# A change to a kernel

A Trainium2 kernel in Tile for eight cores. Each change is traced through the code before it is run; then its result is given, and at the end why.

## The inputs

From the reference program:

~~~python
kernel_name = 'mk_flamingo_gated_d1_seqx_r2_54b98f'
~~~

The reference program's inputs, by name, type and shape, before any split over the cores:

~~~text
x: bfloat16 [32, 256, 512]
ctx_1024: bfloat16 [32, 256, 512]
g_xattn: bfloat16 [1]
g_ffn: bfloat16 [1]
L0_xattn_Wq: bfloat16 [512, 512]
L0_xattn_bq: bfloat16 [512]
L0_xattn_Wk: bfloat16 [512, 512]
L0_xattn_bk: bfloat16 [512]
L0_xattn_Wv: bfloat16 [512, 512]
L0_xattn_bv: bfloat16 [512]
L0_xattn_Wo: bfloat16 [512, 512]
L0_xattn_bo: bfloat16 [512]
L0_ffn_clip_x: bfloat16 [1]
L0_ffn_clip_down: bfloat16 [1]
L0_ffn_w_gate: bfloat16 [1408, 512]
L0_ffn_w_up: bfloat16 [1408, 512]
L0_ffn_w_down: bfloat16 [512, 1408]
~~~

## The kernel

This version passes the check below.

~~~python
from contextlib import ExitStack
import ml_dtypes
import numpy as np
import concourse.bass as bass
from concourse import mybir
from concourse.replica_groups import get_dma_mask_from_physical, logical_to_physical_core_id
F32 = mybir.dt.float32
BF16 = mybir.dt.bfloat16
AF = mybir.ActivationFunctionType
ALU = mybir.AluOpType
AX = mybir.AxisListType
ENG = mybir.EngineType
MAGIC = 12582912.0
LN_SAFE = 35.0
GROUPS = [list(range(8))]
ALL = ("core_a", "core_b", "hbm")
WG, WU, WL, WD, SC, SDB, BLOB = 0, 512, 1024, 1408, 2112, 2120, 2248
def input_shard_spec():
    return {
        "x": (ALL, None, None),
        "ctx_1024": (ALL, None, None),
        "L0_ffn_w_gate": (ALL, None),
        "L0_ffn_w_up": (ALL, None),
        "L0_ffn_w_down": (ALL, None),
    }
def _const_table():
    t = np.zeros((128, 128 + 128 + 6), np.float32)
    t[:, :128] = np.eye(128)
    for q in range(96):
        for r in range(8):
            t[q, 128 + r * 16 + q % 16] = 1.0
        t[q, 256 + q // 16] = 1.0
    return t
def kernel(tc, ins, outs):
    nc = tc.nc
    out = outs[0][:, :, :]
    ins = {k: a[tuple(slice(None) for _ in a.shape)] for k, a in ins.items()}
    es = ExitStack()
    with es:
        _body(tc, nc, ins, out, es)
def _body(tc, nc, ins, out, es):
    es.enter_context(tc.manual_schedule(engines={ENG.PE, ENG.Activation, ENG.DVE, ENG.Pool}))
    x_d = ins["x"].rearrange("b s d -> (b s) d")
    c_d = ins["ctx_1024"].rearrange("b s d -> (b s) d")
    es.enter_context(nc.allow_non_contiguous_dma("small bias loads"))
    es.enter_context(nc.allow_low_precision("bf16 matmul operands"))
    cst = es.enter_context(tc.tile_pool(name="cst", bufs=1))
    small = es.enter_context(tc.tile_pool(name="small", bufs=2))
    wk = es.enter_context(tc.tile_pool(name="wk", bufs=2))
    ps_mm = es.enter_context(tc.tile_pool(name="ps_mm", bufs=2, space=bass.MemoryType.PSUM))
    ps_s = es.enter_context(tc.tile_pool(name="ps_s", bufs=2, space=bass.MemoryType.PSUM))
    ps_o = es.enter_context(tc.tile_pool(name="ps_o", bufs=2, space=bass.MemoryType.PSUM))
    ident_b = cst.tile([128, 128], BF16, name="ident_b")
    tab = cst.tile([128, 262], F32, name="tab")
    ident_d = nc.inline_tensor(np.eye(128, dtype=ml_dtypes.bfloat16), name="ident_d")
    tab_d = nc.inline_tensor(_const_table(), name="tab_d")
    ident_f = tab[:, 0:128]
    jmask = tab[:, 128:256]
    gmask = tab[:, 256:262]
    ones_b = cst.tile([128, 32], BF16, name="ones_b")
    ones_row = cst.tile([1, 128], F32, name="ones_row")
    eps_c = cst.tile([128, 1], F32, name="eps_c")
    magic_c = cst.tile([128, 1], F32, name="magic_c")
    every = cst.tile([128, 8, BLOB], BF16, name="every")
    wleft = cst.tile([128, 2, 3, 4, 128], BF16, name="wleft")
    x2 = cst.tile([128, 8, 512], F32, name="x2")
    sgs = cst.tile([128, 2, 11], F32, name="sgs")
    gates = cst.tile([128, 4], F32, name="gates")
    hbuf = cst.tile([128, 11, 1024], BF16, name="hbuf")
    hmx = cst.tile([128, 23], F32, name="hmx")
    ymx = cst.tile([128, 8], F32, name="ymx")
    qT = cst.tile([128, 4, 1024], BF16, name="qT")
    acc = wk.tile([128, 256], F32, name="acc", tag="f", bufs=3)
    nc.gpsimd.memset(acc[:], 0.0)
    ph1 = ExitStack()
    p1 = ph1.enter_context(tc.tile_pool(name="p1", bufs=1))
    ld = ph1.enter_context(tc.tile_pool(name="ld", bufs=2))
    pp = ph1.enter_context(tc.tile_pool(name="pp", bufs=2))
    raw = ph1.enter_context(tc.tile_pool(name="raw", bufs=4))
    def raw_tile(name):
        return raw.tile([128, 4, 512], BF16, name=name, tag="raw")
    xv = x_d.rearrange("(t p) d -> p t d", p=128)
    x_h = [raw_tile("x0"), raw_tile("x1")]
    cT = p1.tile([128, 4, 1024], BF16, name="cT", tag="t0")
    xT = p1.tile([128, 4, 1024], BF16, name="xT", tag="t1")
    wT = {n: p1.tile([128, 4, 512], BF16, name=f"T_{n}") for n in ("Wk", "Wq", "Wv", "Wo")}
    def load_w(n, r0, r1):
        nc.sync.dma_start_transpose(wT[n][:, :, r0:r1], ins["L0_xattn_" + n][r0:r1, :])
    def load_c(r0, r1):
        nc.sync.dma_start_transpose(cT[:, :, r0:r1], c_d[r0:r1, :])
    nc.scalar.dma_start(x_h[0][:, 0:2], xv[:, 0:2])
    nc.scalar.dma_start(x_h[0][:, 2:4], xv[:, 2:4])
    nc.gpsimd.dma_start(ident_b[:], ident_d[:, :])
    bias = {}
    for n in ("bk", "bq"):
        bias[n] = cst.tile([128, 4], BF16, name=f"sb_{n}")
        nc.gpsimd.dma_start(bias[n][:], ins["L0_xattn_" + n].rearrange("(t p) -> p t", p=128))
    load_w("Wk", 0, 128)
    load_c(0, 256)
    load_w("Wq", 0, 128)
    load_c(256, 512)
    nc.sync.dma_start(x_h[1][:], xv[:, 4:8])
    load_w("Wv", 0, 512)
    load_w("Wk", 128, 512)
    load_w("Wq", 128, 512)
    tgbo = p1.tile([128, 512], F32, name="tgbo")
    for n in ("bv", "bo"):
        bias[n] = tgbo if n == "bo" else cst.tile([128, 512], BF16, name=f"sb_{n}")
        nc.gpsimd.dma_start(bias[n][:], ins["L0_xattn_" + n].unsqueeze(0).broadcast_to([128, 512]))
    gsrc = cst.tile([128, 4], BF16, name="gsrc")
    for k, n in enumerate(("g_xattn", "g_ffn", "L0_ffn_clip_x", "L0_ffn_clip_down")):
        nc.gpsimd.dma_start(gsrc[:, k : k + 1], ins[n].unsqueeze(0).broadcast_to([128, 1]))
    wg_sb = p1.tile([128, 512], BF16, name="wg_sb")
    wu_sb = p1.tile([128, 512], BF16, name="wu_sb")
    wl_sb = p1.tile([96, 512], BF16, name="wl_sb")
    wd_sb = p1.tile([64, 1408], BF16, name="wd_sb")
    nc.sync.dma_start(wg_sb[:], ins["L0_ffn_w_gate"][0:128, :])
    nc.sync.dma_start(wu_sb[:], ins["L0_ffn_w_up"][0:128, :])
    nc.sync.dma_start(wl_sb[0:48, :], ins["L0_ffn_w_gate"][128:176, :])
    nc.sync.dma_start(wl_sb[48:96, :], ins["L0_ffn_w_up"][128:176, :])
    nc.sync.dma_start(wd_sb[:], ins["L0_ffn_w_down"][:, :])
    load_c(512, 1024)
    load_w("Wo", 0, 512)
    nc.sync.dma_start(tab[:], tab_d[:, :])
    nc.scalar.preload_act_table_set("natural_log_exp_and_others")
    warm_in = cst.tile([128, 256], BF16, name="warm_in")
    nc.vector.memset(warm_in[:], 0.0)
    nc.vector.memset(eps_c[:], 1e-5)
    ln256 = cst.tile([128, 1], F32, name="ln256")
    nc.vector.memset(ln256[:], -float(np.log(256.0)))
    def keep_warm(n, cols=256):
        ps = ps_s.tile([128, 512], F32, name="warm", tag="s")
        for _ in range(n):
            nc.tensor.matmul(ps[:, 0:cols], warm_in[:, 0:128], warm_in[:, 0:cols], start=True, stop=True)
    nc.vector.memset(ones_b[:], 1.0)
    nc.vector.memset(ones_row[:], 1.0)
    nc.vector.memset(magic_c[:], MAGIC)
    tgx, tgf, clx, cld = (gates[:, k : k + 1] for k in range(4))
    def make_gates():
        gf = small.tile([128, 4], F32, name="gf")
        nc.scalar.activation(gf[:, 0:2], gsrc[:, 0:2], AF.Exp, scale=2.0)
        nc.scalar.activation(gf[:, 2:4], gsrc[:, 2:4], AF.Exp, scale=-1.0)
        nc.vector.tensor_scalar(gf[:], gf[:], 1.0, None, ALU.add)
        gr = small.tile([128, 4], F32, name="gr")
        nc.vector.reciprocal(gr[:], gf[:])
        nc.vector.tensor_scalar(gates[:, 0:2], gr[:, 0:2], -2.0, 1.0, ALU.mult, ALU.add)
        nc.vector.tensor_scalar(gates[:, 2:4], gr[:, 2:4], 1.0 / 127.0, None, ALU.mult)
        nc.gpsimd.tensor_scalar(tgbo[:], tgbo[:], tgx, None, ALU.mult)
    ident_s = cst.tile([128, 128], F32, name="ident_s")
    def scaled_identity(clip):
        nc.vector.tensor_scalar(ident_s[:], ident_f, clip, None, ALU.mult)
    def residual(b):
        for t in (2 * b, 2 * b + 1):
            nc.gpsimd.tensor_tensor(x2[:, t, :], x_h[t // 4][:, t % 4, :], tgbo[:], ALU.add)
    def ln_stats(src, nt, tag):
        st = small.tile([128, nt, 6], F32, name="st" + tag)
        mv = small.tile([128, nt, 2], F32, name="mv" + tag)
        for t in range(nt):
            nc.vector.bn_stats(st[:, t, :], src[:, t, :])
        for t in range(nt):
            nc.vector.bn_aggr(mv[:, t, :], st[:, t, :])
        return mv
    def ln_rstd(mv, nt, tag):
        lnv = small.tile([128, nt], F32, name="lnv" + tag)
        rs = small.tile([128, nt], F32, name="rs" + tag)
        nc.scalar.activation(lnv[:], mv[:, :, 1], AF.Ln, bias=eps_c[:])
        nc.scalar.activation(rs[:], lnv[:], AF.Exp, scale=-0.5)
        return rs
    def ln_shift(mv, rs, nt, tag):
        nb = small.tile([128, nt], F32, name="nb" + tag)
        nc.vector.scalar_tensor_tensor(nb[:], mv[:, :, 0], -1.0, rs[:], ALU.mult, ALU.mult)
        return nb
    kT = p1.tile([128, 4, 1024], BF16, name="kT")
    v = p1.tile([128, 8, 512], BF16, name="v")
    def evac(eng, dst, ps):
        if eng == "v":
            nc.vector.tensor_copy(dst, ps)
        else:
            nc.scalar.copy(dst, ps)
    xns = {}
    lns = {}
    def s1(b):
        lns[b] = ln_stats(x_h[b // 2][:, 2 * (b % 2) : 2 * (b % 2) + 2], 2, "1")
    def s2(b):
        lns["r", b] = ln_rstd(lns[b], 2, "1")
    def s3(b):
        src = x_h[b // 2][:, 2 * (b % 2) : 2 * (b % 2) + 2]
        mv, rs = lns[b], lns["r", b]
        xn = ld.tile([128, 2, 512], BF16, name="xn")
        for t in range(2):
            nc.vector.tensor_scalar(
                xn[:, t, :], src[:, t, :], mv[:, t, 0:1], rs[:, t : t + 1], ALU.subtract, ALU.mult
            )
        xns[b] = xn
        if b >= 2:
            for t in range(2):
                o = b * 256 + t * 128
                nc.sync.dma_start_transpose(xT[:, :, o : o + 128], xn[:, t, :])
    def xtr(b, eng):
        ps = ps_mm.tile([128, 4, 256], BF16, name="tp", tag="mm")
        for dt in range(4):
            for t in range(2):
                nc.tensor.transpose(
                    ps[:, dt, 128 * t : 128 * t + 128], xns[b][:, t, dt * 128 : dt * 128 + 128], ident_b[:]
                )
        evac(eng, xT[:, :, b * 256 : b * 256 + 256], ps[:])
    def proj(n, src, dst, b, et, tok0, ntok, eng):
        ps = ps_mm.tile([128, ntok], F32, name="pj", tag="mm")
        for dt in range(4):
            nc.tensor.matmul(
                ps[:], wT[n][:, dt, et * 128 : et * 128 + 128], src[:, dt, tok0 : tok0 + ntok],
                start=dt == 0, stop=dt == 3,
            )
        dv = dst[:, et, tok0 : tok0 + ntok]
        if eng == "v":
            nc.vector.tensor_scalar(dv, ps[:], b[:, et : et + 1], None, ALU.add)
        else:
            nc.scalar.activation(dv, ps[:], AF.Identity, bias=b[:, et : et + 1])
    def proj_k(et, tok0, ntok=512, eng="v"):
        proj("Wk", cT, kT, bias["bk"], et, tok0, ntok, eng)
    def proj_q(et, tok0, ntok=512, eng="v"):
        proj("Wq", xT, qT, bias["bq"], et, tok0, ntok, eng)
    def proj_v(t):
        ps = ps_mm.tile([128, 512], F32, name="pv", tag="mm")
        for dt in range(4):
            nc.tensor.matmul(
                ps[:], cT[:, dt, t * 128 : t * 128 + 128], wT["Wv"][:, dt, :], start=dt == 0, stop=dt == 3,
            )
        nc.vector.tensor_tensor(v[:, t, :], ps[:], bias["bv"][:], ALU.add)
    SCALE = 1.0 / float(np.sqrt(32.0))
    pts, oTs = {}, {}
    def scores(u, jp, mT=None):
        b, et = units[u]
        q0 = b * 256
        s = ps_s.tile([128, 2, 2, 256], F32, name="s")
        for kt in range(2):
            for j in range(2):
                r = 32 * (2 * jp + j)
                nc.tensor.matmul(
                    s[:, j, kt, :],
                    kT[r : r + 32, et, q0 + kt * 128 : q0 + kt * 128 + 128],
                    qT[r : r + 32, et, q0 : q0 + 256],
                    start=True, stop=mT is None, tile_position=(r, 0),
                )
                if mT is not None:
                    h = 2 * jp + j
                    nc.tensor.matmul(
                        s[:, j, kt, :], ident_f[0:4, h : h + 1].broadcast_to([4, 128]), mT[:], start=False, stop=True,
                    )
        pt = pp.tile([128, 2, 2, 256], BF16, name="pt", bufs=4)
        nc.scalar.activation(pt[:], s[:], AF.Exp, scale=SCALE)
        pts[u, jp] = pt
    def weighted(u):
        b, et = units[u]
        if et == 0:
            oTs[b] = pp.tile([128, 4, 256], BF16, name="oT", bufs=2)
        o = ps_o.tile([128, 2, 256], F32, name="o")
        for part in range(2):
            for kt in range(2):
                for j in range(4):
                    h = et * 4 + j
                    lhs = v[:, 2 * b + kt, h * 32 : h * 32 + 32] if part == 0 else ones_b[:]
                    nc.tensor.matmul(
                        o[32 * j : 32 * j + 32, part, :], lhs, pts[u, j // 2][:, j % 2, kt, :],
                        start=kt == 0, stop=kt == 1, tile_position=(0, 32 * j),
                    )
        return o
    rrs = {}
    def inverse(u, o):
        rl = pp.tile([128, 256], F32, name="rl", bufs=2)
        rr = pp.tile([128, 256], F32, name="rr", bufs=2)
        nc.scalar.activation(rl[:], o[:, 1, :], AF.Ln, scale=1.0 / 256.0)
        nc.scalar.activation(rr[:], rl[:], AF.Exp, scale=-1.0, bias=ln256[:])
        rrs[u] = rr
        return rl
    def watch(rl):
        sq = wk.tile([128, 256], F32, name="sq", tag="f", bufs=3)
        nc.gpsimd.tensor_tensor(sq[:], rl[:], rl[:], ALU.mult)
        nc.gpsimd.tensor_tensor(acc[:], acc[:], sq[:], ALU.add)
    def normalise(u, o):
        b, et = units[u]
        nc.vector.tensor_tensor(oTs[b][:, et, :], o[:, 0, :], rrs[u][:], ALU.mult)
    ys = [None] * 4
    po = {}
    def wo_mm(t, e0, e1):
        if e0 == 0:
            po[t] = ps_mm.tile([128, 512], F32, name="po", tag="mm")
        oT = oTs[t // 2]
        for et in range(e0, e1):
            nc.tensor.matmul(
                po[t][:], oT[:, et, (t % 2) * 128 : (t % 2) * 128 + 128], wT["Wo"][:, et, :],
                start=et == 0, stop=et == 3,
            )
    def wo_add(t):
        nc.vector.scalar_tensor_tensor(x2[:, t, :], po[t][:], tgx, x2[:, t, :], ALU.mult, ALU.add)
    def wo(t):
        wo_mm(t, 0, 4)
        wo_add(t)
    def t1(b):
        lns["2", b] = ln_stats(x2[:, 2 * b : 2 * b + 2], 2, "2")
    def t2(b):
        rs = ln_rstd(lns["2", b], 2, "2")
        nb = ln_shift(lns["2", b], rs, 2, "2")
        if ys[b] is None:
            ys[b] = raw.tile([128, 2, 512], F32, name="y", tag="raw")
        for k in range(2):
            nc.gpsimd.tensor_scalar(
                ys[b][:, k, :], x2[:, 2 * b + k, :], rs[:, k : k + 1], nb[:, k : k + 1], ALU.mult, ALU.add
            )
    yT = [None, None]
    yps = {}
    def ytr(t):
        if yT[t // 4] is None:
            yT[t // 4] = p1.tile([128, 4, 512], F32, name="yT", tag=f"t{t // 4}")
        ps = ps_mm.tile([128, 4, 128], F32, name="ytp", tag="mm")
        for ht in range(4):
            nc.tensor.transpose(ps[:, ht, :], ys[t // 2][:, t % 2, ht * 128 : ht * 128 + 128], ident_f)
        yps[t] = ps
    def ytr_evac(t, eng):
        evac(eng, yT[t // 4][:, :, (t % 4) * 128 : (t % 4) * 128 + 128], yps[t][:])
    def y0(t):
        return lambda: (ytr(t), ytr_evac(t, "v"))
    def t4(b):
        for k in range(2):
            y_max(2 * b + k)
    def y_max(t):
        nc.vector.tensor_reduce(
            ymx[:, t : t + 1], ys[t // 2][:, t % 2, :], AX.X, ALU.max, apply_absolute_value=True
        )
    units = [(b, et) for et in range(4) for b in range(2)] + [(b, et) for b in (2, 3) for et in range(4)]
    fw, scales_end, scales, left = ffn_weights(tc, nc, ps_mm, p1, small, wk, every, wleft, sgs, wg_sb, wu_sb, wl_sb, wd_sb,
                             ident_f, jmask, gmask)
    def k0(et):
        return lambda: proj_k(et, 0)
    def q0(et):
        return lambda: proj_q(et, 0)
    def k1(et):
        return lambda: proj_k(et, 512)
    def q1(et):
        return lambda: proj_q(et, 512)
    def vv(t):
        return lambda: proj_v(t)
    def w(t):
        return lambda: wo(t)
    def c(f, b):
        return lambda: f(b)
    plan = [
        ([], [k0(1), q0(1), vv(2)], [c(s3, 2), make_gates]),
        ([vv(3)], [k0(2), q0(2)], [c(s3, 3), fw[0]]),
        ([], [k0(3), q0(3)], [fw[1], fw[2]]),
        ([], [vv(4), vv(5)], [fw[3], fw[4]]),
        ([], [k1(0), vv(6)], [fw[5], fw[6], c(residual, 0)]),
        ([], [k1(1), q1(0)], [fw[7]]),
        ([], [q1(1), k1(2)], [fw[8], c(residual, 1)]),
        ([], [w(0), w(1)], [fw[9]]),
        ([], [q1(2), k1(3), q1(3)], [c(scaled_identity, clx)]),
        ([], [w(2), w(3)], [c(t1, 0), c(residual, 2)]),
        ([], [vv(7)], [c(t2, 0), c(t1, 1)]),
        ([], [], [c(t4, 0), c(t2, 1), c(residual, 3)]),
        ([], [w(4), w(5)], [c(t1, 2)]),
        ([], [y0(0)], [c(t2, 2), c(t4, 1)]),
        ([], [y0(1)], [c(t4, 2)]),
        ([], [], []),
    ]
    keep_warm(2 * 10)
    s1(0)
    s2(0)
    proj_k(0, 0, 256, "s")
    s3(0)
    xtr(0, "s")
    s1(1)
    keep_warm(4)
    proj_q(0, 0, 256, "v")
    s2(1)
    s3(1)
    keep_warm(3)
    scores(0, 0)
    scores(0, 1)
    xtr(1, "v")
    proj_k(0, 256, 256)
    s1(2)
    proj_q(0, 256, 256)
    s2(2)
    proj_v(0)
    scores(1, 0)
    scores(1, 1)
    s1(3)
    proj_v(1)
    s2(3)
    nu = len(units)
    for i in range(nu):
        before, behind, other = plan[i]
        if 0 < i < nu - 1:
            scores(i + 1, 0)
            scores(i + 1, 1)
        for f in before:
            f()
        o = weighted(i)
        rl = inverse(i, o)
        for f in behind:
            f()
        normalise(i, o)
        watch(rl)
        for f in other:
            f()
    for t in (6, 7):
        wo_mm(t, 0, 3)
    ys[3] = raw.tile([128, 2, 512], F32, name="y", tag="raw")
    for t in (6, 7):
        wo_mm(t, 3, 4)
    wo_add(6)
    lns[6] = ln_stats(x2[:, 6:7], 1, "36")
    wo_add(7)
    rs6 = ln_rstd(lns[6], 1, "36")
    nb6 = ln_shift(lns[6], rs6, 1, "36")
    nc.gpsimd.tensor_scalar(ys[3][:, 0, :], x2[:, 6, :], rs6[:], nb6[:], ALU.mult, ALU.add)
    lns[7] = ln_stats(x2[:, 7:8], 1, "37")
    rs7 = ln_rstd(lns[7], 1, "37")
    y_max(6)
    nc.vector.tensor_scalar(ys[3][:, 1, :], x2[:, 7, :], lns[7][:, 0, 0:1], rs7[:], ALU.subtract, ALU.mult)
    y_max(7)
    for t in (2, 3):
        ytr(t)
        ytr_evac(t, "s")
    def late_y():
        pl = scales()
        scales_end(pl)
        for t in (4, 5):
            ytr(t)
            ytr_evac(t, "s")
    def max_of(dst, cols, ident, tag):
        m = small.tile([128, 1], F32, name="m" + tag)
        nc.vector.tensor_reduce(m[:], cols, AX.X, ALU.max)
        pt = ps_mm.tile([1, 128], F32, name="mt" + tag, tag="mm")
        nc.tensor.matmul(pt[:], m[:], ident, start=True, stop=True)
        nc.vector.tensor_reduce(dst, pt[:], AX.X, ALU.max)
    def allreduce_max(mine, tag, meanwhile):
        got = cst.tile([1, 8], F32, name="got" + tag)
        with tc.collective(replica_groups=GROUPS, shared_outs=[got[:]], sems=1) as cc:
            inc = cc.remote_dma_broadcast_einops(got[:], mine[:], remote_sem=cc.sems[0], repeat="R p f -> S p (R f)")
            cc.wait_inc(cc.sems[0], inc, acquire=[got[:]])
        meanwhile()
        g = small.tile([1, 2], F32, name="g" + tag)
        nc.vector.tensor_reduce(g[:, 0:1], got[:], AX.X, ALU.max)
        nc.vector.reciprocal(g[:, 1:2], g[:, 0:1])
        pb = ps_o.tile([128, 2], F32, name="pb" + tag, tag="o")
        nc.tensor.matmul(pb[:], ones_row[:], g[:], start=True, stop=True)
        both = cst.tile([128, 2], F32, name="sc" + tag)
        nc.vector.tensor_copy(both[:], pb[:])
        return both[:, 0:1], both[:, 1:2]
    lim = small.tile([1, 1], F32, name="lim")
    flag = cst.tile([1, 1], mybir.dt.int32, name="flag")
    max_of(lim[:], acc[:], ident_f, "l")
    nc.vector.tensor_scalar(flag[:], lim[:], LN_SAFE * LN_SAFE, None, ALU.is_le)
    mine_x = cst.tile([1, 1], F32, name="minex")
    max_of(mine_x[:], ymx[:], ident_s[:], "x")
    def row_max(u):
        b, et = units[u]
        q0 = b * 256
        nm = small.tile([128, 2, 4], F32, name="nm")
        for qt in range(2):
            for jp in range(2):
                ps = ps_s.tile([128, 2, 512], F32, name="sn", tag="s")
                for jj in range(2):
                    r = 32 * (2 * jp + jj)
                    nc.tensor.matmul(
                        ps[:, jj, 0:256], qT[r : r + 32, et, q0 + qt * 128 : q0 + qt * 128 + 128],
                        kT[r : r + 32, et, q0 : q0 + 256], start=True, stop=True, tile_position=(r, 0),
                    )
                nc.vector.tensor_reduce(nm[:, qt, 2 * jp : 2 * jp + 2], ps[:, :, 0:256], AX.X, ALU.max)
        pm = ps_mm.tile([4, 256], F32, name="pm", tag="mm")
        for qt in range(2):
            nc.tensor.matmul(pm[:, qt * 128 : qt * 128 + 128], nm[:, qt, :], ident_f, start=True, stop=True)
        mT = pp.tile([4, 256], F32, name="mT", tag="rl")
        nc.vector.tensor_scalar(mT[:], pm[:], -1.0, None, ALU.mult)
        return mT
    def guarded():
        for b in range(4):
            for u in [k for k in range(len(units)) if units[k][0] == b]:
                mT = row_max(u)
                scores(u, 0, mT)
                scores(u, 1, mT)
                o = weighted(u)
                inverse(u, o)
                normalise(u, o)
            xr = ld.tile([128, 2, 512], BF16, name="xr", tag="xn")
            nc.scalar.dma_start(xr[:], xv[:, 2 * b : 2 * b + 2])
            for k in range(2):
                nc.gpsimd.tensor_tensor(x2[:, 2 * b + k, :], xr[:, k, :], tgbo[:], ALU.add)
                wo(2 * b + k)
            t1(b)
            t2(b)
            t4(b)
        for t in range(4):
            ytr(t)
            ytr_evac(t, "s")
        max_of(mine_x[:], ymx[:], ident_s[:], "x")
    ok = nc.values_load(
        flag[0:1, 0:1], engines=[ENG.PE, ENG.Activation, ENG.DVE, ENG.Pool, ENG.SP], min_val=0, max_val=1
    )
    with tc.If(ok == 0, preferred_fallthrough_block=False):
        guarded()
    nc.scalar.preload_act_table_set("silu_and_others")
    sx, ix = allreduce_max(mine_x, "x", late_y)
    xqT = qT
    def quant_x(half, ht):
        ta = wk.tile([128, 512], F32, name="ta", tag="f", bufs=3)
        src = yT[half][:, ht, :]
        dst = xqT[:, ht, half * 512 : half * 512 + 512]
        if half == 0 and ht == 0:
            nc.vector.tensor_scalar(ta[:], src, ix, MAGIC, ALU.mult, ALU.add)
        elif ht != 2:
            nc.scalar.activation(ta[:], src, AF.Identity, bias=magic_c[:], scale=ix)
        else:
            nc.gpsimd.tensor_scalar(ta[:], src, ix, MAGIC, ALU.mult, ALU.add)
        nc.vector.tensor_scalar(dst, ta[:], MAGIC, 127.0, ALU.subtract, ALU.min)
        nc.vector.tensor_scalar(dst, dst, -128.0, None, ALU.max)
    def gate_up(nt, c, n0=0, n=512):
        pg = ps_s.tile([128, n], F32, name="gate", tag="s")
        pu = ps_o.tile([128, n], F32, name="up", tag="o")
        t0 = nt * 512 + n0
        first = nt == 0 and c == 0
        for g, ht in [(g, ht) for ht in range(4) for g in range(2)] if first else [(g, ht) for g in range(2) for ht in range(4)]:
            ps = pu if g else pg
            if c < 8:
                lhs = every[:, c, g * 512 + ht * 128 : g * 512 + ht * 128 + 128]
            else:
                lhs = wleft[:, g, c - 8, ht, :]
            nc.tensor.matmul(ps[:], lhs, xqT[:, ht, t0 : t0 + n], start=ht == 0, stop=ht == 3)
        sil = wk.tile([128, n], F32, name="sil", tag="f", bufs=3)
        nc.scalar.activation(sil[:], pg[:], AF.Silu, scale=sgs[:, 0, c : c + 1])
        hv = hbuf[:, c, t0 : t0 + n]
        nc.vector.scalar_tensor_tensor(hv, pu[:], sgs[:, 1, c : c + 1], sil[:], ALU.mult, ALU.mult)
        k = nt * 11 + c + (1 if n0 else 0)
        nc.vector.tensor_reduce(hmx[:, k : k + 1], hv, AX.X, ALU.max, apply_absolute_value=True)
    for ht in range(4):
        quant_x(0, ht)
    for t in (6, 7):
        ytr(t)
        ytr_evac(t, "s")
    nc.vector.tensor_scalar(sgs[:], sgs[:], sx, None, ALU.mult)
    for c in range(11):
        gate_up(0, c)
        if c < 6:
            left(c % 2, c // 2)
        if 4 <= c < 8:
            quant_x(1, c - 4)
    scaled_identity(cld)
    for c in range(10):
        gate_up(1, c)
    gate_up(1, 10, 0, 256)
    gate_up(1, 10, 256, 256)
    ph1.close()
    p2 = es.enter_context(tc.tile_pool(name="p2", bufs=1))
    sp = es.enter_context(tc.tile_pool(name="sp", bufs=2))
    recv = p2.tile([128, 8, 7, 512], BF16, name="recv")
    obuf = p2.tile([128, 8, 512], BF16, name="obuf")
    keep_warm(2 * 5)
    mine_h = cst.tile([1, 1], F32, name="mineh")
    max_of(mine_h[:], hmx[:], ident_s[:], "h")
    sh, ih = allreduce_max(mine_h, "h", lambda: keep_warm(2 * 6))
    fs = cst.tile([128, 1], F32, name="fs")
    sdb = every[:, :, SDB : SDB + 128].bitcast(F32)
    hqs = {}
    def quant_h(t):
        ha = sp.tile([128, 11, 128], F32, name="ha")
        hb = sp.tile([128, 11, 128], BF16, name="hb")
        hq = sp.tile([128, 11, 128], BF16, name="hq")
        hqs[t] = hq
        parts = [(0, 2, "v"), (2, 5, "s"), (5, 8, "g"), (8, 11, "s")] if t == 0 else [(0, 11, "s")]
        for c0, c1, eng in parts:
            src = hbuf[:, c0:c1, t * 128 : t * 128 + 128]
            if eng == "s":
                nc.scalar.activation(ha[:, c0:c1], src, AF.Identity, bias=magic_c[:], scale=ih)
            else:
                (nc.vector if eng == "v" else nc.gpsimd).tensor_scalar(ha[:, c0:c1], src, ih, MAGIC, ALU.mult, ALU.add)
        for c0, c1, eng in parts:
            nc.vector.tensor_scalar(hb[:, c0:c1], ha[:, c0:c1], MAGIC, 127.0, ALU.subtract, ALU.min)
            nc.vector.tensor_scalar(hq[:, c0:c1], hb[:, c0:c1], -128.0, None, ALU.max)
    quant_h(0)
    nc.vector.tensor_scalar(fs[:], sh, tgf, None, ALU.mult)
    pieces = [(0, 0, 4), (0, 4, 8)] + [(t, 0, 8) for t in range(1, 7)] + [(7, 0, 4), (7, 4, 8)]
    for t, r0, r1 in pieces:
        if 0 < t < 7 and r0 == 0:
            quant_h(t + 1)
        ps = ps_o.tile([128, r1 - r0, 64], F32, name="dn", tag="o")
        for c in range(11):
            nc.tensor.matmul(
                ps[:], hqs[t][:, c, :], every[:, r0:r1, WD + c * 64 : WD + c * 64 + 64], start=c == 0, stop=c == 10
            )
        tt = sp.tile([128, r1 - r0, 64], F32, name="tt")
        nc.vector.scalar_tensor_tensor(tt[:], ps[:], fs[:], sdb[:, r0:r1], ALU.mult, ALU.mult)
        nc.vector.tensor_tensor(
            obuf[:, t, r0 * 64 : r1 * 64], tt[:].rearrange("p a b -> p (a b)"), x2[:, t, r0 * 64 : r1 * 64], ALU.add
        )
        if t == 0 and r0 == 0:
            quant_h(1)
    ov = out.rearrange("b s d -> (b s) d").rearrange("(r t p) d -> t p r d", t=8, p=128)
    nsem = len(pieces)
    with tc.collective(replica_groups=GROUPS, shared_outs=[recv[:]], sems=nsem) as cc:
        for arm in tc.SwitchCoreId([ENG.Pool, ENG.SP], n=128):
            rank = arm.logical % 8
            base = arm.logical - rank
            node = arm.node_id_4
            def phys(r):
                return logical_to_physical_core_id(base + r, node)
            if rank == 0:
                cc.wait_entry_barrier(synchronizes=[recv[:]])
                inc = sum(bin(get_dma_mask_from_physical(phys(r), int(arm))).count("1") for r in range(1, 8))
                for k, (t, r0, r1) in enumerate(pieces):
                    cols = slice(r0 * 64, r1 * 64)
                    cc.wait_inc(cc.sems[k], inc, acquire=[recv[:, t, :, cols]])
                    nc.sync.dma_start(ov[t, :, 0, cols], obuf[:, t, cols])
                    nc.sync.dma_start(ov[t, :, 1:8, cols], recv[:, t, :, cols])
            else:
                me = int(arm)
                dst = phys(0)
                for k, (t, r0, r1) in enumerate(pieces):
                    cols = slice(r0 * 64, r1 * 64)
                    cc.remote_dma(
                        recv[:, t, rank - 1, cols], obuf[:, t, cols], remote_sem=cc.sems[k],
                        pid=dst % 8, routing_id=arm.pa.rid, dma_engine_mask=get_dma_mask_from_physical(me, dst),
                    )
def ffn_weights(tc, nc, ps_mm, p1, small, wk, every, wleft, sgs, wg_sb, wu_sb, wl_sb, wd_sb,
                ident_f, jmask, gmask):
    blob = p1.tile([128, BLOB], BF16, name="blob")
    nc.gpsimd.memset(blob[:, SC : SC + 8], 0.0)
    nc.gpsimd.memset(blob[:, WL:WD], 0.0)
    sc = blob[:, SC : SC + 8].bitcast(F32)
    sd = small.tile([64, 1], F32, name="sd")
    invs = {}
    def absmax(k, src, n, w, q0, q1):
        if q0 == 0:
            invs["m", k] = small.tile([n, 2], F32, name=f"wmx{k}")
        mx = invs["m", k]
        nc.vector.tensor_reduce(
            mx[:, q0 : q0 + 1], src[:, q0 * (w // 2) : q1 * (w // 2)], AX.X, ALU.max, apply_absolute_value=True
        )
    def prep(k, src, n, w):
        if k < 3:
            absmax(k, src, n, w, 0, 2)
            mx = invs["m", k][:, 0:1]
        else:
            absmax(k, src, n, w, 1, 2)
            both = small.tile([n, 1], F32, name="wmx")
            nc.vector.tensor_tensor(both[:], invs["m", k][:, 0:1], invs["m", k][:, 1:2], ALU.max)
            mx = both[:]
        s = sc[0:n, k : k + 1] if k < 3 else sd[:]
        nc.vector.tensor_scalar(s, mx, 1.0 / 127.0, None, ALU.mult)
        inv = small.tile([n, 1], F32, name=f"winv{k}")
        nc.vector.reciprocal(inv[:], s)
        wq = p1.tile([n, w], BF16, name=f"wq{k}", tag="wqs" if k < 3 else "wqd", bufs=2 if k < 3 else 1)
        wrs = []
        for q in range(2):
            wr = wk.tile([n, w // 2], F32, name=f"wr{k}", tag="wr")
            nc.gpsimd.tensor_scalar(wr[:], src[:, q * (w // 2) : (q + 1) * (w // 2)], inv[:], MAGIC, ALU.mult, ALU.add)
            wrs.append(wr)
        invs[k] = (wq, wrs)
    def finish(k, src, n, w):
        wq, wrs = invs[k]
        for q in range(2):
            wr = wrs[q]
            if k < 3:
                nc.vector.tensor_scalar(wq[:, q * 256 : q * 256 + 256], wr[:], MAGIC, None, ALU.subtract)
            else:
                wr3 = wr[:].rearrange("p (r i) -> p r i", r=4)
                nc.vector.tensor_scalar(
                    wq[:, q * 512 : q * 512 + 512].rearrange("p (r i) -> p r i", r=4),
                    wr3[:, :, 0:128], MAGIC, None, ALU.subtract,
                )
                nc.vector.tensor_scalar(
                    wq[:, 1024:1408].rearrange("p (c r i) -> p r c i", c=3, r=8)[:, 4 * q : 4 * q + 4],
                    wr3[:, :, 128:176].rearrange("p r (c i) -> p r c i", c=3), MAGIC, None, ALU.subtract,
                )
        if k < 3:
            o = (WG, WU, WL)[k]
            nc.sync.dma_start_transpose(blob[:, o : o + 4 * n].rearrange("p (h i) -> p h i", h=4), wq[:])
        else:
            nc.sync.dma_start_transpose(blob[:, WD : WD + 704].rearrange("p (c o) -> p c o", c=11), wq[:])
    def gather():
        pd = ps_mm.tile([128, 64], F32, name="pd", tag="mm")
        nc.tensor.matmul(pd[:], sd[:].broadcast_to([64, 128]), ident_f[0:64, 0:64], start=True, stop=True)
        nc.vector.tensor_copy(blob[:, SDB : SDB + 128].bitcast(F32), pd[:])
        with tc.collective(replica_groups=GROUPS, shared_outs=[every[:]], sems=1) as cc:
            inc = cc.remote_dma_broadcast_einops(every[:], blob[:], remote_sem=cc.sems[0], repeat="R p f -> S p R f")
            cc.wait_inc(cc.sems[0], inc, acquire=[every[:]])
    def left(g, c):
        o = g * 48 + c * 16
        nc.vector.tensor_copy(
            wleft[:, g, c].rearrange("p h (r i) -> p r h i", r=8),
            every[:, :, WL:WD].rearrange("p r (h x) -> p r h x", h=4)[:, :, :, o : o + 16],
        )
    def scales():
        es_f = every[:, :, SC : SC + 8].bitcast(F32)
        nc.vector.tensor_copy(sgs[:, :, 0:8], es_f[:, :, 0:2].rearrange("p r g -> p g r"))
        lm = small.tile([96, 8, 16], F32, name="lm")
        nc.vector.tensor_tensor(
            lm[:], jmask[0:96, :].rearrange("p (r j) -> p r j", r=8), es_f[0:96, :, 2:3].broadcast_to([96, 8, 16]),
            ALU.mult,
        )
        pl = ps_mm.tile([128, 6], F32, name="pl", tag="mm")
        nc.tensor.matmul(pl[:], lm[:].rearrange("p r j -> p (r j)"), gmask[0:96, :], start=True, stop=True)
        return pl
    def scales_mm(pl):
        nc.vector.tensor_copy(sgs[:, :, 8:11], pl[:].rearrange("p (g c) -> p g c", g=2))
    ws = ((0, wg_sb, 128, 512), (1, wu_sb, 128, 512), (2, wl_sb, 96, 512), (3, wd_sb, 64, 1408))
    def th(f, k, *a):
        return lambda: f(*ws[k], *a)
    thunks = [
        th(prep, 0), th(finish, 0), th(prep, 1), th(finish, 1), th(prep, 2), th(finish, 2),
        th(absmax, 3, 0, 1), th(prep, 3), th(finish, 3),
    ]
    return [*thunks, gather], scales_mm, scales, left
~~~

## The check

Each version is built for the chip and then run in the instruction-level simulator with its race detector on. The run must end, and the outputs must be finite and agree with the reference within bounds. A version can fail by a data race, a semaphore race, a deadlock, NaN or inf, wrong values, a read of memory that it has not written, or a refusal by the build. The simulator fills memory that was never written with NaN and refuses most reads of bytes that still belong to an earlier tile. Tile gives a tile its slot at its first write; tiles of one tag take their slots in the order in which the code first writes them, while other ready work may be reordered; a deadlock over slots is found when the kernel is built. The race detector takes semaphore waits and drains, with what follows from them, as order. Queue order serves between TensorE's matmuls and transposes, except in the row-tile case below; on another engine it does not order a compute instruction's write after an earlier compute instruction's read, whatever the distance. It also counts as data races, when nothing orders them, two engines on one PSUM bank and 32-partition quadrant, reads included; two matmuls from different row tiles of one tiling mode into one bank and quadrant; and two Pool instructions in which different Q7 cores both read or both write the same 16 partitions, the cores being counted from each operand's start partition. A wait on an engine's compute instruction covers its earlier compute instructions. Most reads of SBUF or PSUM bytes last written under another tensor's name are refused, padding included.

## Change 1, to the kernel above

~~~diff
--- before.py
+++ after.py
@@ -451,7 +451,7 @@
     lim = small.tile([1, 1], F32, name="lim")
     flag = cst.tile([1, 1], mybir.dt.int32, name="flag")
     max_of(lim[:], acc[:], ident_f, "l")
-    nc.vector.tensor_scalar(flag[:], lim[:], LN_SAFE * LN_SAFE, None, ALU.is_le)
+    nc.vector.tensor_scalar(flag[:], lim[:], LN_SAFE * LN_SAFE, None, ALU.is_gt)
     mine_x = cst.tile([1, 1], F32, name="minex")
     max_of(mine_x[:], ymx[:], ident_s[:], "x")
     def row_max(u):
~~~

### Trace

1. The diff has one hunk. In the line that writes `flag[:]`, a [1,1] int32 tile in `cst`, the compare op changes from `ALU.is_le` to `ALU.is_gt`. Shape, engine (DVE), operands, tags and semaphores stay the same. The consumer is `ok = nc.values_load(flag[0:1, 0:1], ...)`, then `tc.If(ok == 0, ...)`, whose body is `guarded()`.

2. Legality: both compares yield 0 or 1, and `min_val=0, max_val=1` still holds. `guarded()` was already traced and built, so slots, space and operands are those of a version that builds. H and a slot deadlock at build are not introduced.

3. Value of the flag. `acc` starts at 0 and takes 16 squares of `rl = Ln(sum/256)`. The limit is 35*35 = 1225. Layer-normed queries give sums near 256, so `rl` is small and `lim` should be far below 1225. The old flag was 1 and the body was skipped; the new flag is 0 and the body runs on every core. The question becomes whether the fallback is correct when executed.

4. Are its inputs alive? `kT`, `v`, `wT["Wo"]` and `tgbo` are in `p1`, which closes only at `ph1.close()`, later. `qT` is in `cst`, and `quant_x` overwrites it only after the If. `yT[0]` takes `cT`'s slot (t0), and the fallback never reads `cT` or `xT`. The raw slots of `x_h` have gone to `ys[2]` and `ys[3]`, but the residual is loaded again: `nc.scalar.dma_start(xr[:], xv[:, 2 * b : 2 * b + 2])`. G finds no place here.

5. `row_max`: `nm[q, qt, head]` is the max over 256 keys. `pm` is [4,256] through the identity, and `mT = -pm`. For h=0, `ident_f[0:4, 0:1]` broadcast to [4,128] selects row 0 of `mT`, adding -max[q] to each key; h=3 selects row 3. The bias enters before SCALE, matching an unscaled max. Softmax is invariant to it, sums are at least about 1, and `Ln` stays finite.

6. Tags: `mT` shares "rl" with two slots, so the sequence is mT, rl, mT, rl. `mT` is last read in `scores(u, 1, mT)`, before the next `mT` is written. `pt` has four slots and two are used per unit. `oT` is first written at et=0, and the units of each b arrive as et 0..3.

7. Accumulation bits in `s`: 4 KiB, two banks, one per j. kt=0: start clears bank j, then the bias adds. kt=1: start clears the bits again, but kt=0 is complete and its data stays. Per the Trainium skill's PSUM page, only bits are cleared. The sums hold.

8. Row tiles: for jp=0, j=1 the score matmul is at `tile_position=(32, 0)`, and the bias matmul, K=4 at partition 0 with no position, writes the same bank right behind it. For jp=1 the row tiles are 64 and 96. The Trainium skill's PSUM page warns that different row tiles of one tiling mode collide in a bank. If the default is a 32-row tile at row 0, this is a race; if it is the whole array, the modes differ. The printed lines do not fix the default tile size, so this stays open. `row_max` itself gives each jj its own bank (512 columns, 256 used).

9. Downstream: `x2[:, 2b+k]` is rebuilt from `xr + tgbo`, and `wo` adds `po*tgx` once, so nothing is doubled. `t1`, `t2`, `t4` rewrite `ys` and `ymx` for b=0..3, tiles 6 and 7 included. `yT[0]` is rewritten for t=0..3, while tiles 4..7 are transposed after the If from the new `ys`. `mine_x` is recomputed with `ident_s`, still scaled by `clx`, before the broadcast reads it.

10. Engines and collectives: all five engines load the flag. `xr` is plain DMA on the scalar queue. Exp and Ln run before `preload_act_table_set("silu_and_others")`. All cores take the same branch and no collective lies inside it, so no core waits on a missing peer.

11. Weighing: the fallback computes the same function, with its data alive and every result rewritten. The riskiest access is the bias matmul into bank j after a score matmul at row 32, 64 or 96; B is the alternative should the K=4 default be a 32-row tile. No printed line closes that point. Values otherwise agree, by `mine_x` and `x2` being rebuilt. The forecast is a pass with reduced confidence.

Verdict before the run: it passes the check (chance of passing: 57 in 100).

### Result

The version failed with a data race.

~~~text
concourse.bass_interp.WorkerRaceCondition: Worker process crashed during simulation: 1 (exit code 1), 2 (exit code 1), 3 (exit code 1), 4 (exit code 1), 5 (exit code 1), 6 (exit code 1), 7 (exit code 1), 8 (exit code 1)
Worker 1 raised bass_rust.PsumBankConflict: PSUM bank conflict (core 0): PE WRITE(s_1374) and the earlier PE WRITE(s_1374) both use PSUM bank 5, partitions 0-31, and nothing orders them: the earlier instruction is PE instruction #1168 and engine PE is only synchronized with PE instructions through #1163. PSUM collision: two Tensor Engine matmuls from different row tiles (stationary operands at SBUF partitions 32 and 0, tiling mode 32x128) write the same PSUM bank quadrant (partitions 0-127 and 0-127) without ordering. The PE array runs different row tiles of one tiling mode concurrently; on tr [cut]
Prior Instruction I-1377 :  PE Matmult out=[dt.float32@s_1374_set+512:[[1024, 128], [1, 256]]] in=[dt.bfloat16@qT_128_set+131072:[[4096, 32], [1, 256]], dt.bfloat16@kT_197_set+131072:[[4096, 32], [1, 128]]] start_tensor_calc=True stop_tensor_calc=False tile_size=(32, 128) tile_position=(32, 0) ldweights=False  layer=timed_kernel
Current Instruction I-1378 :  PE Matmult out=[dt.float32@s_1374_set+512:[[1024, 128], [1, 256]]] in=[dt.float32@mT_1372_set:[[256, 4], [1, 256]], dt.float32@tab_115_set+1:[[262, 4], [0, 128]]] start_tensor_calc=False stop_tensor_calc=True tile_size=(32, 128) tile_position=(0, 0)  layer=timed_kernel
Prior Instruction Traceback:
File "kernel.py", line 40, in kernel
_body(tc, nc, ins, out, es)
File "kernel.py", line 502, in _body
guarded()
File "kernel.py", line 481, in guarded
scores(u, 0, mT)
File "kernel.py", line 239, in scores
nc.tensor.matmul(
~~~

## Trying a fix

Step 8 found it: I-1378, the bias matmul, gets tile (32, 128) at row 0 and writes bank 5 behind I-1377 at row 32 in `s_1374`. The bias must use row tile `r`, so `mT` must hold each head's maxima on partitions `r` to `r+31`, for every unit.

~~~diff
--- before.py
+++ after.py
@@ -244,7 +244,7 @@
                 )
                 if mT is not None:
-                    h = 2 * jp + j
                     nc.tensor.matmul(
-                        s[:, j, kt, :], ident_f[0:4, h : h + 1].broadcast_to([4, 128]), mT[:], start=False, stop=True,
+                        s[:, j, kt, :], ident_f[r : r + 32, r : r + 1].broadcast_to([32, 128]), mT[r : r + 32, :],
+                        start=False, stop=True, tile_position=(r, 0),
                     )
         pt = pp.tile([128, 2, 2, 256], BF16, name="pt", bufs=4)
@@ -469,8 +469,13 @@
                     )
                 nc.vector.tensor_reduce(nm[:, qt, 2 * jp : 2 * jp + 2], ps[:, :, 0:256], AX.X, ALU.max)
-        pm = ps_mm.tile([4, 256], F32, name="pm", tag="mm")
+        pm = ps_mm.tile([128, 256], F32, name="pm", tag="mm")
         for qt in range(2):
-            nc.tensor.matmul(pm[:, qt * 128 : qt * 128 + 128], nm[:, qt, :], ident_f, start=True, stop=True)
-        mT = pp.tile([4, 256], F32, name="mT", tag="rl")
+            for h in range(4):
+                nc.tensor.matmul(
+                    pm[32 * h : 32 * h + 32, qt * 128 : qt * 128 + 128],
+                    nm[:, qt, h : h + 1].broadcast_to([128, 32]), ident_f,
+                    start=True, stop=True, tile_position=(0, 32 * h),
+                )
+        mT = pp.tile([128, 256], F32, name="mT", tag="rl")
         nc.vector.tensor_scalar(mT[:], pm[:], -1.0, None, ALU.mult)
         return mT
~~~

Each score and its bias now share row tile `r`, so queue order serves. Column `r` of the identity picks one of 32 equal rows, so the sum is unchanged. `pm` and `mT` keep their bytes per partition, and each `pm` start touches only its own quadrant. New risks are float32 matmuls in 32-column tiles, and a second fault in the fallback that the race hid. Both look smaller than the chance of a pass. Chance of passing: 80 in 100.

The patched version passed the check.

The diff gives each score and its bias matmul the same row tile, and the run shows that the race is gone and that the whole fallback passes; the patched version was not run on a chip. The patch cures the fault and keeps the flipped flag. It gives up two `pm` matmuls per unit for eight. "The bias must use row tile `r`" is too strong: a wait between the two writes would also order them. Nor must the maxima fill partitions `r` to `r+31`: a head's maxima on fewer partitions of that strip, with as many rows of the identity, would also serve. Neither hunk was run alone.

## Why change 1 failed

The deciding rule is on the PSUM page that step 8 names: different row tiles of one tiling mode may not write one bank and quadrant at the same time, and queue order does not order them. Before the change the flag was 1, so `tc.If(ok == 0, ...)` skipped `guarded()`. The fault is real on a chip too: that page gives error 1004 at four or more columns per matmul, and these write 256.

The trace in hindsight. Step 8 found the exact pair, then left it open: "The printed lines do not fix the default tile size, so this stays open", and step 11 forecast a pass on top of it. The Trainium skill's TensorE page says that the row of a tile position follows the start partition of the operands: partition 0 for `mT[:]` and `ident_f[0:4, ...]`, against 32, 64 and 96 for three of the four heads. A four-row operand fits one 32-row strip, so the 32-row mode was the reading to weigh most.

Step 3 was right that the passing kernel skipped the fallback, so that pass proved nothing about how it runs. Step 7 is right about bits, but accumulation into one bank and quadrant from two row tiles of one tiling mode also needs an order that queue order does not give. The finding of steps 4 and 9 that the fallback's data is alive and its results are rewritten held: the patched version ran that branch and passed.

To carry over. When a change makes a dormant branch run, check every two matmuls of one tiling mode that write one bank and quadrant, accumulating or not: they need the same row tile, or a wait or an explicit drain between them. Work this out by taking the row tile of a matmul without `tile_position` from its operands' start partition and row count; the tiling mode, 32x128 in the message, counts its columns too.
